# A change to a kernel

A Trainium2 kernel in raw Bass. Each change is traced through the code before it is run; then its result is given, and at the end why.

## The inputs

From the reference program:

~~~python
kernel_name = 'mk_adaln_ffn_d1_seqx_r4_ede8f9'
_drawn_inputs = setup_inputs
def setup_inputs(seed: int=0):
    np.random.seed(seed)
    _w = jnp.asarray
    def _rec_inputs():
        import jax
        import jax.numpy as jnp
        _rk = jax.random.key(seed)
        x = -0.000125 + 0.9999 * jax.random.normal(jax.random.fold_in(_rk, 1), (32, 256, 256), jnp.float32)
        _lenS = 256 - jax.random.randint(jax.random.fold_in(_rk, 7), (32,), 0, max(1, 256 // 4) + 1, jnp.int32)
        _lenS2 = 256 - jax.random.randint(jax.random.fold_in(_rk, 8), (32,), 0, max(1, 256 // 4) + 1, jnp.int32)
        cond_1024 = 0.00513981 + 1.0024 * jax.random.normal(jax.random.fold_in(_rk, 11), (32, 256), jnp.float32)
        return (x, cond_1024)
    x, cond_1024 = _rec_inputs()
    def _L0_cond_setup():
        import jax, jax.numpy as jnp
        import numpy as np
        IN_FEATURES = 256
        OUT_FEATURES = 256
        BATCH = 32
        SEQ = 256
        EPS = 1e-08
        key = jax.random.key(seed)
        k1, k2, k3 = jax.random.split(key, 3)
        Efou = jax.random.normal(k1, (BATCH, SEQ, IN_FEATURES), dtype=jnp.float32)
        y = jax.random.normal(k2, (BATCH, IN_FEATURES), dtype=jnp.float32)
        weight = jax.random.normal(k3, (IN_FEATURES, OUT_FEATURES), dtype=jnp.float32)
        return {'Efou': Efou, 'y': y, 'weight': weight}
    _L0_cond_all = _L0_cond_setup()
    _L0_cond_in = {k: v for k, v in _L0_cond_all.items() if k in ('weight',)}
    del _L0_cond_all
    def _L0_ffn_setup():
        import jax, jax.numpy as jnp
        import numpy as np
        B, S, D = (4, 512, 256)
        EXP = 4
        H = EXP * D
        E = 8
        TOP_K = 2
        key = jax.random.key(seed)
        ks = jax.random.split(key, 8)
        scale1 = 1.0 / np.sqrt(D)
        scale2 = 1.0 / np.sqrt(H)
        x = jax.random.normal(ks[0], (B, S, D), dtype=jnp.float32)
        W1 = jax.random.uniform(ks[1], (E, D, H), jnp.float32, -scale1, scale1)
        b1 = jax.random.uniform(ks[2], (E, H), jnp.float32, -scale1, scale1)
        W2 = jax.random.uniform(ks[3], (E, H, D), jnp.float32, -scale2, scale2)
        b2 = jax.random.uniform(ks[4], (E, D), jnp.float32, -scale2, scale2)
        Wr = jax.random.uniform(ks[5], (D, E), jnp.float32, -scale1, scale1)
        br = jax.random.uniform(ks[6], (E,), jnp.float32, -scale1, scale1)
        return {'input_emb': x, 'W1': W1, 'b1': b1, 'W2': W2, 'b2': b2, 'Wr': Wr, 'br': br}
    _L0_ffn_all = _L0_ffn_setup()
    _L0_ffn_in = {k: v for k, v in _L0_ffn_all.items() if k in ('W1', 'b1', 'W2', 'b2', 'Wr', 'br')}
    del _L0_ffn_all
    return {'x': x, 'cond_1024': cond_1024, 'L0_cond_weight': _L0_cond_in['weight'], 'L0_ffn_W1': _L0_ffn_in['W1'], 'L0_ffn_b1': _L0_ffn_in['b1'], 'L0_ffn_W2': _L0_ffn_in['W2'], 'L0_ffn_b2': _L0_ffn_in['b2'], 'L0_ffn_Wr': _L0_ffn_in['Wr'], 'L0_ffn_br': _L0_ffn_in['br']}
def setup_inputs(seed=0):
    import zlib
    import numpy as np
    out = dict(_drawn_inputs(seed))
    spreads = {}
    factors = {'L0_ffn_b1': 5.447, 'L0_ffn_b2': 4.419}
    for name, (base, spread) in spreads.items():
        noise = np.random.default_rng([zlib.crc32(name.encode()), seed]).standard_normal(out[name].shape)
        drawn = base * np.exp(spread * noise) if base else spread * noise
        out[name] = jnp.asarray(drawn.astype(out[name].dtype))
    for name, factor in factors.items():
        out[name] = (out[name] * factor).astype(out[name].dtype)
    return out
~~~

## The kernel

This version passes the check below. Parts that the changes do not touch are left out, as marked.

~~~python
import concourse.bass as bass
from concourse import mybir
from contextlib import ExitStack
def bass_adaln_moe_ffn(
    nc: bass.Bass,
    x: bass.AP,
    xT: bass.AP,
    condT: bass.AP,
    w: bass.AP,
    wT: bass.AP,
    wr: bass.AP,
    br: bass.AP,
# ... lines 13 to 17 left out
):
# ... lines 19 to 25 left out
    ds = bass.ds
    P = 128
    T, D = x.shape
    DC = D // P
    B = condT.shape[2]
    S = T // B
    ST = S // P
    NT = T // P
    E = br.shape[0]
    HC = b1.shape[2]
    NQ = experts.shape[1]
    CQ = HC // NQ
    QW = experts.shape[3]
    W1Q = DC * CQ * P
    TOPK = 2
    Q = (out.shape[0] - T) // P
    TB = Q * P
    UNITS = TOPK * T // P
    QB = 2
    TBT = QB * P
# ... lines 46 to 48 left out
    NSC = Q * NA + QB * (MAXB - NA)
# ... lines 50 to 55 left out
    LAG = 2
    LAG_WIDE = 3
    NHP = 3
    NHX = 4
    HP = 2
# ... lines 61 to 71 left out
    GT = U * ST
    NG = NT // GT
    HT = NT // 2
# ... lines 75 to 78 left out
    TG = P // JW
    NTG = NT // TG
    HG = NTG // 2
# ... lines 82 to 89 left out
    HPT = 3
# ... lines 91 to 102 left out
    with ctx:
        def sb(name, shape, dt, stack=ctx):
            return stack.enter_context(nc.sbuf_tensor(name, shape, dt))
        def sem(name):
            return ctx.enter_context(nc.semaphore(name))
# ... lines 108 to 117 left out
        b1_all = sb("b1_all", [P, E, HC], f32)
# ... lines 119 to 128 left out
        raw = [sb(f"raw{k}", [P, QW], f32) for k in range(NQ)]
# ... lines 130 to 132 left out
        w_parts = [sb(f"w_parts{k}", [P, 2, QW], f32r) for k in range(NQ // 2)]
# ... lines 134 to 158 left out
        before = sb("before", [P, P], bf16)
# ... lines 160 to 189 left out
        began = sb("began", [P, NQ], f32)
# ... lines 191 to 226 left out
        w_parts += [sb(f"w_parts{k}", [P, 2, QW], f32r, stage_b) for k in range(NQ // 2, NQ)]
        w_hi = [parts[:, 0, :] for parts in w_parts]
        w_lo = [parts[:, 1, :] for parts in w_parts]
        h = [sb(f"h{i}", [P, TB], f32, stage_b) for i in range(NHP)]
        h_hi = [sb(f"h_hi{i}", [P, TB], f32r, stage_b) for i in range(NHX)]
        h_lo = [sb(f"h_lo{i}", [P, TB], f32r, stage_b) for i in range(NHX)]
        z_hi = sb("z_hi", [P, DC, TB], f32r, stage_b)
        z_lo = sb("z_lo", [P, DC, TB], f32r, stage_b)
# ... lines 235 to 246 left out
        def x_slot(j):
            if j % NXS < U // XG:
                return x_buf[:, j % NXS]
            return raw[2 + j % NXS - U // XG][:].rearrange("p (c s) -> p c s", c=DC)
        psum = ctx.enter_context(nc.psum_tensor("psum", [P, 8, 512], f32))
        bank = [psum[:, i, :] for i in range(8)]
# ... lines 253 to 279 left out
        h_ps = [bank[i] for i in range(HPT)]
        y_ps = [bank[NHP + q] for q in range(Q)]
        zt_ps = [bank[NHP + Q + c] for c in range(DC)]
        zt_last = [bank[NHP - 1 + c][:, 0:P] for c in range(DC)]
# ... lines 284 to 329 left out
        s_negrow = sem("s_negrow")
        s_away = sem("s_away")
        s_rowhot = sem("s_rowhot")
        s_rowhot2 = sem("s_rowhot2")
        s_expert_bias = sem("s_expert_bias")
        s_part = sem("s_part")
        s_psb = sem("s_psb")
        s_tab = sem("s_tab")
        s_dec = sem("s_dec")
        s_early = sem("s_early")
        s_blocks = sem("s_blocks")
        s_idx_early = sem("s_idx_early")
        s_idx = sem("s_idx")
        s_raw = [sem(f"s_raw{k}") for k in range(NQ)]
        s_whi = sem("s_whi")
        s_wlo = sem("s_wlo")
        s_idxg = sem("s_idxg")
        s_idxp = sem("s_idxp")
        s_get = sem("s_get")
        s_first = [sem(f"s_first{q}") for q in range(Q)]
        s_hhi_act = sem("s_hhi_act")
        s_put = sem("s_put")
        s_zt = sem("s_zt")
        s_zhi = sem("s_zhi")
        s_zlo = sem("s_zlo")
        s_zt_part = sem("s_zt_part")
        s_zhi_part = sem("s_zhi_part")
        s_zlo_part = sem("s_zlo_part")
        s_rnext = sem("s_rnext")
        s_rcur = sem("s_rcur")
        s_b2r = sem("s_b2r")
        s_h1 = sem("s_h1")
        s_relu = sem("s_relu")
        s_hhi = sem("s_hhi")
        s_hlo = sem("s_hlo")
        s_h2 = sem("s_h2")
        s_rows_done = sem("s_rows_done")
# ... lines 367 to 372 stand in the diff
        N_BIAS = 2
        N_EARLY = 2
        N_BLOCKS = 5
        def back(c, n=NHP):
            return n if c >= n else c + 1 + (HC - 1 - c) % n
        def tiles_of(b, tail):
            return QB * b + MOVED if tail else Q * b
        def by_tile(a):
            return a.rearrange("p e n -> p n e")
        def last_of(eng):
            eng.wait_ge(s_blocks, N_BLOCKS)
            return eng.value_load(n_blocks[0:1, 1:2], min_val=NB_MIN - 1 - NA, max_val=MAXB - 1 - NA) + NA
        def row_hot_at(g):
            if g < HG:
                return early_row_hot[g][:]
            return row_hot[(LATE_DVE + LATE_ACT).index(g)][:]
        def is_early(b):
            return isinstance(b, int) and b < N1
        def row_of(b):
            return z_row[b % 2] if is_early(b) else z_row[0]
        def y_at(b):
            if isinstance(b, int) and b == NA - 1:
                return y_other
            return y[b % 2] if isinstance(b, int) and b < N1 - 1 else y[0]
        def rows_here(eng, b, tail=False):
            if tail:
                eng.wait_ge(s_get, b * (16 * QB) + 16 * (QB + MOVED - QB))
            elif isinstance(b, int) and b == 0:
                for q in range(Q):
                    eng.wait_ge(s_first[q], 16)
            else:
                eng.wait_ge(s_get, b * (16 * Q))
        def act_hi(b, c, tail=False):
            if tail:
                return c in TAIL_HI
            return isinstance(b, int) and b < N1 - 1 and c in ACT_HI
        def two_sums(b, tail):
# ... lines 410 to 414 left out
        def expert_of(eng, b):
# ... lines 416 to 420 left out
            return eng.value_load(block_expert[0:1, ds(b, 1)], min_val=0, max_val=E - 1)
        def segment_of(eng, b):
            if is_early(b):
                return eng.value_load(early_expert[0:1, b:b + 1], min_val=0, max_val=E - 1)
            return eng.value_load(block_segment[0:1, ds(b, 1)], min_val=0, max_val=NSEG - 1)
        block = ctx.enter_context(nc.Block())
        @block.sync
        def _(sp):
# ... lines 429 to 439 left out
            def store_z(g):
                sp.wait_ge(s_pick, (g + 1) * N_PICK)
                sp.dma_start(z_rows[ds(g * GT * P, GT * P), :].rearrange("(n p) z -> p n z", p=P),
                             z_of_group[g]).then_inc(s_zst[g], 16)
            def load_weights(e, k):
                sp.dma_start(raw[k][:], experts[e, k]).then_inc(s_raw[k], 16)
# ... lines 446 to 479 left out
            sp.dma_start(b1_all[:], b1).then_inc(s_expert_bias, 16)
# ... lines 481 to 491 left out
            for g in range(1, NSEG):
# ... lines 493 to 495 left out
                for k in range(NQ):
                    sp.wait_ge(s_raw[k], g * 16)
                    sp.wait_ge(s_wlo, b * NQ + k + 1)
# ... lines 499 to 501 left out
            for k in range(NQ):
                sp.wait_ge(s_raw[k], NSEG * 16)
        @block.gpsimd
        def _(pool):
# ... lines 506 to 535 left out
            def x_lo_of(b):
                pool.wait_ge(s_xhi, b + 1)
                pool.tensor_tensor(out=x_lo[b % NX][:], in0=x_s[b % NS][:], in1=x_hi[b % NX][:].bitcast(f32),
                                   op=ALU.subtract).then_inc(s_xlo, 1)
# ... lines 540 to 573 left out
            def gather(b, tail=False):
                tiles = QB if tail else Q
                pool.tensor_copy(idx_get[:, 0:tiles], idx_all[:, ds(tiles_of(b, tail), tiles)]).then_inc(s_idxg, 1)
# ... lines 577 to 596 left out
            def scatter_add(b, tail=False):
                tiles = QB if tail else Q
                pool.tensor_copy(idx_put[:, 0:tiles], idx_all[:, ds(tiles_of(b, tail), tiles)]).then_inc(s_idxp, 1)
# ... lines 600 to 648 left out
            pool.tensor_copy(idx_last[:, 0:QB], idx_all[:, ds(tiles_of(last, True), QB)]).then_inc(s_idx_last, 1)
# ... lines 650 to 656 left out
        def _(act):
# ... lines 658 to 695 left out
            def aways(n, r, g, half):
                if half == 0 and n >= 1:
                    act.wait_ge(s_rowhot2, n)
                for t in range(half * TG // 2, (half + 1) * TG // 2):
                    for k in range(TOPK):
                        act.activation(away[:, t, k, :], iota_row[:], ACT.Abs,
                                       bias=neg_row[:, k, (g - r * HG) * TG + t:(g - r * HG) * TG + t + 1]
                                       ).then_inc(s_away, 1)
            def row_hot_of(n):
                act.wait_ge(s_part, HG)
                act.wait_ge(s_away, (n + 1) * TG * TOPK)
                act.activation(row_hot_at(LATE_ACT[n]), away[:], ACT.Relu, bias=ones[:, 0:1],
# ... lines 708 to 715 left out
            def col_of_of(r, o, a):
                act.wait_ge(s_column, 2 * r + o + 1)
                tiles = slice(0, NT if r else HT)
                act.activation(col_of[:, tiles, a, :, o], by_tile(column[o][:, :, tiles]), ACT.Copy,
                               bias=float(o)).then_inc(s_colof, 1)
            def weights_hi(b, k, seg, fresh):
                act.wait_ge(s_raw[k], seg * 16 + 16)
                if not fresh:
                    act.wait_ge(s_h2, (b - 1) * HC + (k + 1) * CQ)
                act.activation(w_hi[k][:], raw[k][:], ACT.Copy).then_inc(s_whi, 1)
            def z_hi_of(b, fresh, width=TB):
                act.wait_ge(s_zt, b + 1)
                if not fresh:
                    act.wait_ge(s_h1, b * HC)
                for c in range(DC):
                    act.activation(z_hi[:, c, 0:width], zt_ps[c][:, 0:width], ACT.Copy).then_inc(s_zhi, 1)
            COPIES = ((0, 4), (0, 6), (1, 0), (1, 4))
            def copy_x(i):
                rows = T // INIT
                act.dma_start(out[ds(i * rows, rows), :], x[ds(i * rows, rows), :]).then_inc(s_init[i * 2 // INIT], 16)
            def second_half(b, c):
# ... lines 737 to 743 left out
                if (b, c) in ((3, 6), (5, 0)):
                    g = 2 if b == 3 else 3
                    act.wait_ge(s_latepick, N_PICK)
                    act.dma_start(z_rows[ds(g * GT * P, GT * P), :].rearrange("(n p) z -> p n z", p=P),
                                  z_of_group[g]).then_inc(s_zst[g], 16)
                if (b, c) == (5, 6):
                    act.wait_ge(s_negrow, 2)
                    aways(0, 1, LATE_ACT[0], 0)
                if (b, c) == (5, 7):
                    aways(0, 1, LATE_ACT[0], 1)
                if b in (6, 7) and c == 4:
                    hot_scaled(1, b - 6)
                if (b, c) == (6, 3):
                    row_hot_of(0)
                if (b, c) == (6, 6):
                    aways(1, 1, LATE_ACT[1], 0)
                if (b, c) == (6, 7):
                    aways(1, 1, LATE_ACT[1], 1)
                if (b, c) == (7, 3):
                    row_hot_of(1)
                if (b, c) == (7, 6):
                    aways(2, 1, LATE_ACT[2], 0)
                if (b, c) == (7, 7):
                    aways(2, 1, LATE_ACT[2], 1)
                if (b, c) == (8, 3):
                    row_hot_of(2)
                if b in (8, 9) and c == 4:
                    for g in range(BG):
                        partial_of(HG + (b - 8) * BG + g)
                if b == 9 and c in (6, 7):
                    col_of_of(1, 0, c - 6)
                if b == 10 and c in (3, 4):
                    col_of_of(1, 1, c - 3)
            def block_of_act(b, fresh, tail=False, final=False, known=None):
                wide = tail or is_early(b)
                width, n_h = (TBT, HPT) if tail else (TB, HP)
                if known is None:
                    e = expert_of(act, b)
                    seg = segment_of(act, b)
                    if not final:
# ... lines 784 to 790 stand in the diff
                    if act_hi(b, c, tail):
                        act.wait_ge(s_h2, b * HC + c + 1 - NHX)
                        act.activation(h_hi[c % NHX][:, 0:width], h_ps[c % n_h][:, 0:width], ACT.Relu,
                                       bias=b1_all[:, ds(e, 1), c]).then_inc(s_hhi_act, 1)
                    act.activation(h[c % NHP][:, 0:width], h_ps[c % n_h][:, 0:width], ACT.Relu,
                                   bias=b1_all[:, ds(e, 1), c]).then_inc(s_relu, 1)
                    if c == 0 and isinstance(b, int) and b < N1:
                        weights_hi(b, 2, seg, fresh)
                    if c == 1 and tail:
                        weights_hi(b, 3, seg, fresh)
                    if c == (2 if tail else 1):
                        act.wait_ge(s_rcur, b + 1)
                        for q in range(QB if tail else Q):
                            act.activation(b2_r[:, q, :], b2_all[:, ds(e, 1), :].rearrange("p a d -> p (a d)"),
                                           ACT.Copy, scale=r_cur[:, q:q + 1]).then_inc(s_b2r, 1)
                    if c == 2 and not tail:
                        weights_hi(b, 3, seg, fresh)
                    if c == (5 if wide else 4) and not final:
                        weights_hi(b + 1, 0, seg_next, False)
                    if c == 5 and not wide:
# ... lines 811 to 818 stand in the diff
                if not (isinstance(b, int) and b < N1 - 1):
                    weights_hi(b + 1, 2, seg_next, False)
            for b in range(HB, HB + NS - 1):
                act.wait_ge(s_zps, b - NS + 1)
                x_s_of(b)
            for b in range(HB, B - NZ):
                z_copy(b)
                if b in AT_SCALED:
                    hot_scaled(0, AT_SCALED.index(b))
                if b == AT_PARTS:
                    for g in range(BG):
                        partial_of(g)
                if b == AT_COLUMN:
                    break
                act.wait_ge(s_zps, b)
                x_s_of(b + NS - 1)
                if b == HB:
                    exps(1)
            for a in range(2):
                col_of_of(0, 0, a)
            for g in range(BG, HG):
                partial_of(g)
            x_s_of(B - 1)
            act.wait_ge(s_early, N_EARLY)
            seg_first = segment_of(act, 0)
            weights_hi(0, 0, seg_first, True)
            weights_hi(0, 1, seg_first, True)
            z_copy(B - 3)
            z_copy(B - 2)
            seg_second = segment_of(act, 1)
            act.wait_ge(s_bias, N_BIAS * 16)
            act.wait_ge(s_expert_bias, 2 * 16)
            act.wait_ge(s_zt_part, 1)
            for c in range(DC):
                act.activation(z_hi[:, c, 0:FIRST_ROWS], zt_ps[c][:, 0:FIRST_ROWS], ACT.Copy).then_inc(s_zhi_part, 1)
            act.wait_ge(s_zt, 1)
            for c in range(DC):
                act.activation(z_hi[:, c, FIRST_ROWS:TB], zt_last[c], ACT.Copy).then_inc(s_zhi, 1)
# ... lines 857 to 866 left out
        def _(dve):
# ... lines 868 to 877 left out
            def w_m_lo(u):
                for c in range(DC):
                    dve.tensor_tensor(out=w_m[u][:, 1, c, 0:D], in0=w_sb[:, c, :],
                                      in1=w_m[u][:, 0, c, 0:D].bitcast(f32), op=ALU.subtract).then_inc(s_w, 1)
# ... lines 882 to 905 left out
            for c in range(DC):
# ... lines 907 to 909 left out
                dve.tensor_tensor(out=m_all[:, 1, c, :], in0=m_ps[c][:, 0:HB * E],
                                  in1=m_all[:, 0, c, :].bitcast(f32), op=ALU.subtract).then_inc(s_w, 1)
# ... lines 912 to 928 left out
            def pick_step(n, g):
                if g < 2:
                    width, tiles, zs = GT, slice(g * GT, (g + 1) * GT), z_of_group[g]
                    tie, rest, prefer_g = tie_ps, rest_ps, prefer_ps
                    counted, base = s_pick, g * N_PICK
                else:
                    width, tiles, zs = HT, slice(HT, NT), z_all[:]
                    tie, rest = tie_late[:], rest_late[:]
                    counted, base = s_latepick, 0
                logit_g, expo_g = logit[:, 0:width], expo[:, 0:width]
# ... lines 939 to 941 left out
                prefer_all = prefer[:].unsqueeze(1).to_broadcast([P, width, E])
                def over_e(a):
                    return a[:, 0:width].unsqueeze(2).to_broadcast([P, width, E])
                if n == 1:
# ... lines 946 to 951 left out
                    bias = bias_ps if g < 2 else br_rep[:].unsqueeze(1).to_broadcast([P, width, E])
                    ins = dve.tensor_tensor(out=rest, in0=scores, in1=bias, op=ALU.add)
                else:
                    dve.wait_ge(counted, base + n - 1)
                if n == 2:
                    ins = dve.tensor_reduce(top[:, 0:width], rest, AX.X, ALU.max)
                if n == 3:
                    ins = dve.tensor_tensor(out=logit_g, in0=rest, in1=over_e(top), op=ALU.subtract)
# ... lines 960 to 963 left out
                if n == 5:
                    ins = dve.tensor_reduce(best[:, 0:width], tie, AX.X, ALU.max)
# ... lines 966 to 970 left out
                if n == 8:
                    ins = dve.tensor_reduce(top2[:, 0:width], rest, AX.X, ALU.max)
# ... lines 973 to 976 left out
                if n == 11:
                    ins = dve.tensor_reduce(best2[:, 0:width], rest, AX.X, ALU.max)
# ... lines 979 to 987 left out
                if n == 15:
                    ins = dve.tensor_reduce(total2[:, 0:width], rest, AX.X, ALU.add)
                if n == 16:
                    ins = dve.reciprocal(inv2[:, 0:width], total2[:, 0:width])
# ... lines 992 to 1002 left out
            def position(n, r):
# ... lines 1004 to 1013 left out
                if n == 2:
                    signal(dve.tensor_tensor(out=ahead[:] if r else ahead_ps, in0=incl[r][:], in1=total_ps,
                                             op=ALU.subtract), s_place)
# ... lines 1017 to 1032 left out
                if n == 9:
                    dve.scalar_tensor_tensor(out=neg_row[:], in0=over[:, 0], scalar=float(P), in1=place[:],
                                             op0=ALU.mult, op1=ALU.subtract).then_inc(s_negrow, 1)
# ... lines 1036 to 1055 left out
            def full_blocks(n):
# ... lines 1057 to 1068 left out
                if n == 5:
                    signal(dve.tensor_tensor(out=full_from[:], in0=ends[:, 0:E], in1=full_ps, op=ALU.subtract), s_block)
# ... lines 1071 to 1078 left out
            def early_experts():
                for k in range(NQ):
                    dve.memset(began[:, k:k + 1], 0.0).then_inc(s_wlo, 1)
# ... lines 1082 to 1155 left out
            def second_half(n):
# ... lines 1157 to 1193 left out
                if n == 36:
                    last(s_block)
                    dve.tensor_tensor(out=late_e[:], in0=nb_e[:], in1=full_e[:], op=ALU.subtract).then_inc(s_block, 1)
# ... lines 1197 to 1207 left out
                if n == 37:
                    last(s_block)
                    dve.tensor_tensor_scan(given_to[:], ones[:, 0:E], give[:], 0.0, ALU.mult, ALU.add).then_inc(s_block, 1)
                    signal(dve.tensor_tensor(out=late_e[:], in0=late_e[:], in1=give[:], op=ALU.subtract), s_block)
# ... lines 1212 to 1228 left out
                if n == 39:
                    last(s_block)
                    signal(dve.tensor_tensor(out=late_e[:], in0=ends[:, E:2 * E], in1=ends[:, E - 1:2 * E - 1],
                                             op=ALU.subtract), s_block)
# ... lines 1233 to 1236 left out
                    dve.tensor_tensor(out=jump[:], in0=ends[:, E - 1:2 * E - 1], in1=ends[:, 0:E],
                                      op=ALU.subtract).then_inc(s_block, 1)
# ... lines 1239 to 1245 left out
                if n == 40:
# ... lines 1247 to 1256 left out
                    signal(dve.scalar_tensor_tensor(out=begin[:], in0=ends[:, 2 * E - 1:NSEG - 1], scalar=float(QB), in1=whole_q[:],
                                                    op0=ALU.mult, op1=ALU.subtract), s_block)
# ... lines 1259 to 1262 left out
                    signal(dve.scalar_tensor_tensor(out=jump_tail[:], in0=jump_tail[:], scalar=float(MOVED), in1=jump[:],
                                                    op0=ALU.add, op1=ALU.subtract), s_block)
# ... lines 1265 to 1288 left out
                if n == 54:
                    last(s_block)
                    dve.tensor_scalar(block_segment[:], ended[:], float(NSEG - 1), None, ALU.min).then_inc(s_blocks, 1)
                    dve.wait_ge(s_blocks, 4)
                    dve.tensor_single_scalar(block_expert[:], block_segment[:], E - 1, op=ALU.bitwise_and).then_inc(s_blocks, 1)
                if n == 56:
                    dve.wait_ge(s_colps, 2)
                    step(dve.tensor_copy(col_j[:], col_ps[:]), s_colj)
                if 57 <= n <= 60:
                    some = slice((n - 57) * BG, (n - 56) * BG)
                    dve.tensor_tensor(out=col_hot[:, some, :],
                                      in0=iota_col[:].unsqueeze(1).to_broadcast([P, BG, NSC]),
                                      in1=col_j[:, some].unsqueeze(2).to_broadcast([P, BG, NSC]),
                                      op=ALU.is_equal).then_inc(s_colhot, 1)
                if n == 61:
                    dve.wait_ge(s_tab, 2)
                    signal(dve.scalar_tensor_tensor(out=free_id[:], in0=table_ps, scalar=0.0, in1=spare[:, 0:NSC],
                                                    op0=ALU.is_equal, op1=ALU.mult), s_block)
                if n == 62:
                    last(s_block)
                    dve.scalar_tensor_tensor(out=idx_all[:, 0:NSC], in0=free_id[:], scalar=-1.0, in1=table_ps,
                                             op0=ALU.add, op1=ALU.add).then_inc(s_idx, 1)
                    dve.tensor_scalar(idx_all[:, NSC:NSC + Q], spare[:, NSC:NSC + Q], -1.0, None, ALU.add).then_inc(s_idx, 1)
            TURN = ({2: (1, 2), 4: (3,), 5: (4, 5)},
                    {2: (6, 7, 8), 4: (9, 10), 5: (11, 12)},
                    {2: (13,), 4: (14, 15), 5: (16, 17)},
                    {2: (18, 19), 4: (20, 21), 5: (22, 23)},
                    {2: (24, 25, 26), 4: (27,), 5: (28,), 6: (29,)},
                    {2: (30,), 4: (34, 35), 5: (31,)},
                    {2: (32,), 4: (33,), 5: (36, 37)},
                    {2: (38,), 4: (39,), 5: (40,)},
                    {2: (41, 42), 4: (43,), 5: (44, 45)},
                    {2: (46, 47), 4: (48,), 5: (49, 50)},
                    {2: (51,), 4: (52,), 5: (53,), 6: (54,)},
                    {2: (56, 57), 4: (58,), 5: (59, 60)},
                    {2: (61, 62)})
            def weights_lo(b, k):
# ... lines 1326 to 1331 stand in the diff
                    dve.tensor_tensor(out=z_lo[:, c, 0:width], in0=zt_ps[c][:, 0:width], in1=z_hi[:, c, 0:width].bitcast(f32),
                                      op=ALU.subtract).then_inc(s_zlo, 1)
            def take_weights(b, fresh, tail=False, known=None):
                tiles = QB if tail else Q
                e = expert_of(dve, b) if known is None else known
                rows_here(dve, b, tail)
                if not fresh:
                    dve.wait_ge(s_rcur, b)
                dve.tensor_copy(r_next[:, 0:tiles],
                                row_of(b)[:, 0:tiles, ds(e + D, 1)].rearrange("p q a -> p (q a)")).then_inc(s_rnext, 1)
            def y_of(b, counted=s_y, tail=False):
                tiles = QB if tail else Q
                dve.wait_ge(s_b2r, tiles_of(b + 1, tail))
                if tail and isinstance(b, int) and b == NA:
                    dve.wait_ge(s_put, NA * (16 * Q))
                elif tail:
                    dve.wait_ge(s_put, b * (16 * QB) + 16 * (Q + MOVED))
                else:
                    dve.wait_ge(s_put, (b if isinstance(b, int) and b < N1 - 1 else b + 1) * (16 * Q))
                def low_sum(q):
                    dve.scalar_tensor_tensor(out=b2_r[:, q, :], in0=y_ps[q][:, D:2 * D], scalar=r_cur[:, q:q + 1],
                                             in1=b2_r[:, q, :], op0=ALU.mult, op1=ALU.add).then_inc(s_low_sum, 1)
                def whole_sum(q):
                    dve.scalar_tensor_tensor(out=y_at(b)[:, q, :], in0=y_ps[q][:, 0:D], scalar=r_cur[:, q:q + 1],
                                             in1=b2_r[:, q, :], op0=ALU.mult, op1=ALU.add).then_inc(counted, 1)
                two = two_sums(b, tail)
                for q in range(tiles):
                    if q < tiles - 1:
                        dve.wait_ge(s_rows_done, b * (tiles - 1) + q + 1 + (NA * (Q - QB) if tail else 0))
                    else:
                        dve.wait_ge(s_h2, (b + 1) * HC)
                    if not two:
                        whole_sum(q)
                        continue
                    low_sum(q)
                    if q >= 1:
                        dve.wait_ge(s_low_sum, (b - N1 + 1) * Q + q)
                        whole_sum(q - 1)
                if two:
                    dve.wait_ge(s_low_sum, (b - N1 + 2) * Q)
                    whole_sum(tiles - 1)
            def weights_of_block(b, fresh, tail=False):
                dve.wait_ge(s_rnext, b + 1)
                if not fresh:
                    dve.wait_ge(s_y, tiles_of(b, tail))
                dve.tensor_copy(r_cur[:], r_next[:]).then_inc(s_rcur, 1)
            def block_of_dve(b, fresh, tail=False, final=False):
                width = TBT if tail else TB
                wide = tail or is_early(b)
                after_tail = tail and not (isinstance(b, int) and b == NA)
                if after_tail:
                    given = sum(c in TAIL_HI for c in (HC - 2, HC - 1))
                else:
                    given = sum(act_hi(b - 1, c) for c in (HC - 2, HC - 1)) if isinstance(b, int) and b >= 1 else 0
                if not fresh:
                    y_of(b - 1, s_y, after_tail)
# ... lines 1388 to 1393 stand in the diff
                    if act_hi(b, c, tail):
                        dve.wait_ge(s_hhi_act, hhi_act(b, c, tail))
                        given += 1
                    else:
                        dve.tensor_copy(h_hi[i][:, 0:width], h[c % NHP][:, 0:width]).then_inc(s_hhi, 1 + given)
                        given = 0
# ... lines 1400 to 1408 stand in the diff
                    if c == (6 if wide else 4) and not final:
                        weights_lo(b + 1, 0)
                    if c == 5 and not wide:
                        weights_lo(b + 1, 1)
# ... lines 1413 to 1420 stand in the diff
            e_first = expert_of(dve, 0)
            dve.wait_ge(s_first[0], 16)
            weights_lo(0, 0)
            weights_lo(0, 1)
            for c in range(DC):
                dve.wait_ge(s_zhi_part, c + 1)
                dve.tensor_tensor(out=z_lo[:, c, 0:FIRST_ROWS], in0=zt_ps[c][:, 0:FIRST_ROWS],
                                  in1=z_hi[:, c, 0:FIRST_ROWS].bitcast(f32), op=ALU.subtract).then_inc(s_zlo_part, 1)
            for c in range(DC):
                dve.wait_ge(s_zhi, c + 1)
                dve.tensor_tensor(out=z_lo[:, c, FIRST_ROWS:TB], in0=zt_last[c],
                                  in1=z_hi[:, c, FIRST_ROWS:TB].bitcast(f32), op=ALU.subtract).then_inc(s_zlo, 1)
            take_weights(0, True, known=e_first)
            for b in range(N1):
                block_of_dve(b, b == 0)
            with dve.Fori(N1, NA) as b:
                block_of_dve(b, False)
            block_of_dve(NA, False, True)
            block_of_dve(NA + 1, False, True)
            last_block = last_of(dve)
            with dve.Fori(NA + 2, last_block) as b:
                block_of_dve(b, False, True)
            block_of_dve(last_block, False, True, True)
            y_of(last_block, s_y_last, True)
            dve.wait_ge(s_put, last_block * (16 * QB) + 16 * (Q + MOVED + QB))
            dve.tensor_copy(r_cur[:], r_next[:]).then_inc(s_rcur, 1)
        @block.tensor
        def _(pe):
            pe.wait_ge(s_ys, 3)
            for oc in range(DC):
                for c in range(DC):
                    ins = pe.matmul(d_ps[:, oc * B:(oc + 1) * B], w2_sb[:, c, oc * P:(oc + 1) * P], ys2[:, c, :],
                                    start=(c == 0), stop=(c == DC - 1))
            ins.then_inc(s_sum, 1)
            pe.wait_ge(s_const, N_CONST)
            pe.wait_ge(s_d, 5)
            for c in range(DC):
# ... lines 1458 to 1530 left out
            def table(r):
                groups, width = (NTG, NSC) if r else (HG, NSC1)
                pe.wait_ge(s_colhot, 1 + 4 * r)
                for g in range(groups):
                    pe.wait_ge(s_psb, g + 1)
                    ins = pe.matmul(table_ps[:, 0:width], partial[:, g * P:(g + 1) * P], (col_hot if r else col_hot_early)[:, g, :],
# ... lines 1537 to 1554 left out
            pe.wait_ge(s_whi, 1)
# ... lines 1556 to 1560 left out
                    pe.wait_ge(s_hot2, 2 * TOPK)
                    for g in range(HG, HG + BG):
                        parts(1, g)
                if (b, c) == (8, 6):
                    for g in range(HG + BG, NTG):
                        parts(1, g)
                if (b, c) == (10, 6):
                    pe.wait_ge(s_psb, NTG)
                    columns(1)
                if (b, c) == (11, 7):
                    table(1)
            def transpose_tile(b, q, c):
                return pe.transpose(zt_ps[c][:, q * P:(q + 1) * P].bitcast(f32r),
                                    row_of(b)[:, q, c * P:(c + 1) * P].bitcast(f32r), ident_r[:])
            def transpose_z(b, tail=False):
                rows_here(pe, b, tail)
                for c in range(DC):
                    for q in range(QB if tail else Q):
                        ins = transpose_tile(b, q, c)
                ins.then_inc(s_zt, 1)
            def w1(part, c, dc):
                o = dc * CQ * P + (c % CQ) * P
                return part[c // CQ][:, o:o + P]
            def w2(part, c):
                o = W1Q + (c % CQ) * D
                return part[c // CQ][:, o:o + D]
            def first_product(b, c, fresh, tail):
                width, n_h = (TBT, HPT) if tail else (TB, HP)
                if c % CQ == 0:
                    pe.wait_ge(s_wlo, (b + 1) * NQ + c // CQ + 1)
                if not (fresh and c < HP):
                    pe.wait_ge(s_relu, b * HC + c + 1 - (back(c, HPT) if tail else HP))
                hp = h_ps[c % n_h][:, 0:width]
                for dc in range(DC):
                    if c == 0:
                        pe.wait_ge(s_zlo, b * DC + dc + 1)
                    pe.matmul(hp, w1(w_hi, c, dc), z_hi[:, dc, 0:width], start=(dc == 0), stop=False)
# ... lines 1598 to 1603 stand in the diff
                yp = y_ps[q][:, 0:D]
                if two:
                    o = W1Q + (c % CQ) * D
                    both = y_ps[q][:, 0:2 * D].rearrange("p (k d) -> p k d", k=2)
                    if c == 0:
                        pe.matmul(both, hi, w_parts[c // CQ][:, :, o:o + D], start=True, stop=False)
                        return pe.matmul(yp, lo, w2(w_hi, c), start=False, stop=False)
                    pe.matmul(yp, lo, w2(w_hi, c), start=False, stop=False)
                    return pe.matmul(both, hi, w_parts[c // CQ][:, :, o:o + D], start=False, stop=(c == HC - 1))
                pe.matmul(yp, hi, w2(w_hi, c), start=(c == 0), stop=False)
                pe.matmul(yp, hi, w2(w_lo, c), start=False, stop=False)
                return pe.matmul(yp, lo, w2(w_hi, c), start=False, stop=(c == HC - 1))
            def second_product(b, c, fresh, tail):
                tiles = QB if tail else Q
                pe.wait_ge(s_hlo, b * HC + c + 1)
                if c == 0 and fresh:
                    pe.wait_ge(s_zcopy, B - HB)
                if c == 0 and not fresh:
                    pe.wait_ge(s_y, tiles_of(b, tail))
                for q in range(tiles):
                    ins = rows_of_product(c, q, two_sums(b, tail))
                    if c == HC - 1 and q < tiles - 1:
                        ins.then_inc(s_rows_done, 1)
                ins.then_inc(s_h2, 1)
# ... lines 1628 to 1634 stand in the diff
                        elif c == HC - 1:
                            ins.then_inc(s_rows_done, 1)
            def block_of_pe(b, fresh, tail=False, final=False, at_rows=4):
                lag = LAG_WIDE if tail or is_early(b) else LAG
# ... lines 1639 to 1646 stand in the diff
                if final:
                    last_products(b, lag)
                    return
                for c in range(HC - lag, HC):
                    second_product(b, c, fresh, tail)
            pe.wait_ge(s_first[0], 16)
            project_plain(B - 1, range(1))
            pe.wait_ge(s_zcopy, B - HB - 1)
            for q in range(Q - 1):
                pe.wait_ge(s_first[q], 16)
                for c in range(DC):
                    ins = transpose_tile(0, q, c)
            ins.then_inc(s_zt_part, 1)
            pe.wait_ge(s_first[Q - 1], 16)
            for c in range(DC):
                ins = pe.transpose(zt_last[c].bitcast(f32r), row_of(0)[:, Q - 1, c * P:(c + 1) * P].bitcast(f32r),
                                   ident_r[:])
            ins.then_inc(s_zt, 1)
            project_plain(B - 1, range(1, ST))
            for b in range(N1):
                block_of_pe(b, b == 0)
            with pe.Fori(N1, NA) as b:
                block_of_pe(b, False)
            last = last_of(pe)
            block_of_pe(NA, False, True)
            block_of_pe(NA + 1, False, True, at_rows=6)
            with pe.Fori(NA + 2, last) as b:
                block_of_pe(b, False, True)
            block_of_pe(last, False, True, True)
def kernel(**inputs):
    import numpy as _np
    import concourse.bacc as _bacc
    from concourse import mybir as _mybir
    from concourse.bass_utils import run_bass_kernel_spmd as _run
    P = 128
    Q = 3
    a = {k: _np.asarray(v) for k, v in inputs.items()}
    x = a["x"]
    B, S, D = x.shape
    w = a["L0_cond_weight"]
    W1, W2 = a["L0_ffn_W1"], a["L0_ffn_W2"]
    E, _, H = W1.shape
    HC, DC, NQ = H // P, D // P, 4
    q1 = W1.reshape(E, DC, P, NQ, H // NQ).transpose(0, 3, 2, 1, 4).reshape(E, NQ, P, -1)
    q2 = W2.reshape(E, NQ, HC // NQ, P, D).transpose(0, 1, 3, 2, 4).reshape(E, NQ, P, -1)
    arrays = {
# ... lines 1693 to 1700 left out
        "b1": a["L0_ffn_b1"].reshape(E, HC, P).transpose(2, 0, 1),
        "b2": a["L0_ffn_b2"],
    }
    NT = B * S // P
# ... lines 1705 to 1716 left out
~~~

## The check

Each version is built for the chip and then run in the instruction-level simulator with its race detector on. The run must end, and the outputs must be finite and agree with the reference within bounds. A version can fail by a data race, a semaphore race, a deadlock, NaN or inf, wrong values, a read of memory that it has not written, or a refusal by the build. The simulator fills memory that was never written with NaN and refuses most reads of bytes that still belong to an earlier tile.

## Change 1, to the kernel above

~~~diff
--- before.py
+++ after.py
@@ -367,6 +367,11 @@
         s_low_sum = sem("s_low_sum")
         s_idx_last = sem("s_idx_last")
         s_y_last = sem("s_y_last")
+        s_wlo_first = sem("s_wlo_first")
+        s_h1_tile = sem("s_h1_tile")
+        s_hhi_tile = sem("s_hhi_tile")
+        s_relu_tile = sem("s_relu_tile")
+        s_hlo_tile = sem("s_hlo_tile")
         s_y = sem("s_y")
         N_CONST = 20
         N_FOLD = 2
@@ -784,7 +789,23 @@
                         seg_next = segment_of(act, b + 1)
                 else:
                     e, seg, seg_next = known
+                def first_tile_of_last(c):
+                    act.wait_ge(s_h1_tile, 1)
+                    act.wait_ge(s_hlo, b * HC + c + 1 - back(c))
+                    act.wait_ge(s_h2, b * HC + c + 1 - NHX)
+                    act.activation(h_hi[c % NHX][:, 0:P], h_ps[c % n_h][:, 0:P], ACT.Relu,
+                                   bias=b1_all[:, ds(e, 1), c]).then_inc(s_hhi_tile, 1)
+                    act.activation(h[c % NHP][:, 0:P], h_ps[c % n_h][:, 0:P], ACT.Relu,
+                                   bias=b1_all[:, ds(e, 1), c]).then_inc(s_relu_tile, 1)
+                    act.wait_ge(s_h1_tile, 2)
+                    act.activation(h_hi[c % NHX][:, P:width], zt_ps[0][:, 0:P], ACT.Relu,
+                                   bias=b1_all[:, ds(e, 1), c]).then_inc(s_hhi_tile, 1)
+                    act.activation(h[c % NHP][:, P:width], zt_ps[0][:, 0:P], ACT.Relu,
+                                   bias=b1_all[:, ds(e, 1), c]).then_inc(s_relu_tile, 1)
                 for c in range(HC):
+                    if final and c == HC - 1:
+                        first_tile_of_last(c)
+                        return
                     act.wait_ge(s_h1, b * HC + c + 1)
                     if not (fresh and c < NHP):
                         act.wait_ge(s_hlo, b * HC + c + 1 - back(c))
@@ -811,8 +832,6 @@
                         weights_hi(b + 1, 1, seg_next, False)
                     if is_early(b):
                         second_half(b, c)
-                if final:
-                    return
                 z_hi_of(b + 1, False, width)
                 if wide:
                     weights_hi(b + 1, 1, seg_next, False)
@@ -1326,6 +1345,13 @@
                 dve.wait_ge(s_whi, b * NQ + k + 1)
                 dve.tensor_tensor(out=w_lo[k][:], in0=raw[k][:], in1=w_hi[k][:].bitcast(f32),
                                   op=ALU.subtract).then_inc(s_wlo, 1)
+            def w1_lo(b, k):
+                dve.wait_ge(s_whi, b * NQ + k + 1)
+                dve.tensor_tensor(out=w_lo[k][:, 0:W1Q], in0=raw[k][:, 0:W1Q], in1=w_hi[k][:, 0:W1Q].bitcast(f32),
+                                  op=ALU.subtract).then_inc(s_wlo_first, 1)
+            def w2_lo(k):
+                dve.tensor_tensor(out=w_lo[k][:, W1Q:], in0=raw[k][:, W1Q:], in1=w_hi[k][:, W1Q:].bitcast(f32),
+                                  op=ALU.subtract).then_inc(s_wlo, 1)
             def z_lo_of(b, width=TB):
                 for c in range(DC):
                     dve.wait_ge(s_zhi, b * DC + c + 1)
@@ -1388,6 +1414,17 @@
                 weights_of_block(b, fresh, tail)
                 for c in range(HC):
                     i = c % NHX
+                    if final and c == HC - 1:
+                        dve.wait_ge(s_relu_tile, 1)
+                        dve.wait_ge(s_hhi_tile, 1)
+                        dve.wait_ge(s_h2, b * HC + c + 1 - NHX)
+                        dve.tensor_tensor(out=h_lo[i][:, 0:P], in0=h[c % NHP][:, 0:P], in1=h_hi[i][:, 0:P].bitcast(f32),
+                                          op=ALU.subtract).then_inc(s_hlo_tile, 1)
+                        dve.wait_ge(s_relu_tile, 2)
+                        dve.wait_ge(s_hhi_tile, 2)
+                        dve.tensor_tensor(out=h_lo[i][:, P:width], in0=h[c % NHP][:, P:width],
+                                          in1=h_hi[i][:, P:width].bitcast(f32), op=ALU.subtract).then_inc(s_hlo_tile, 1)
+                        return
                     dve.wait_ge(s_relu, b * HC + c + 1)
                     if not (fresh and c < NHX):
                         dve.wait_ge(s_h2, b * HC + c + 1 - NHX)
@@ -1400,9 +1437,13 @@
                         dve.wait_ge(s_hhi, b * HC + c + 1)
                     dve.tensor_tensor(out=h_lo[i][:, 0:width], in0=h[c % NHP][:, 0:width], in1=h_hi[i][:, 0:width].bitcast(f32),
                                       op=ALU.subtract).then_inc(s_hlo, 1)
-                    if c == (0 if tail else 1):
+                    if final and c in (0, 2):
+                        w1_lo(b, 2 + c // 2)
+                    elif final and c in (1, 3):
+                        w2_lo(2 + c // 2)
+                    if c == (0 if tail else 1) and not final:
                         weights_lo(b, 2)
-                    if c == (2 if tail else 3):
+                    if c == (2 if tail else 3) and not final:
                         weights_lo(b, 3)
                     if c == (4 if fresh else 3) and not final:
                         take_weights(b + 1, False, tail)
@@ -1413,8 +1454,6 @@
                     if isinstance(b, int) and b < len(TURN):
                         for n in TURN[b].get(c, ()):
                             second_half(n)
-                if final:
-                    return
                 z_lo_of(b + 1, width)
                 if wide:
                     weights_lo(b + 1, 1)
@@ -1598,6 +1637,22 @@
                     pe.matmul(hp, w1(w_hi, c, dc), z_lo[:, dc, 0:width], start=False, stop=False)
                     ins = pe.matmul(hp, w1(w_lo, c, dc), z_hi[:, dc, 0:width], start=False, stop=(dc == DC - 1))
                 ins.then_inc(s_h1, 1)
+            def first_product_of_last(b, c):
+                if c // CQ >= 2 and c % CQ == 0:
+                    pe.wait_ge(s_wlo_first, c // CQ - 1)
+                elif c % CQ == 0:
+                    pe.wait_ge(s_wlo, (b + 1) * NQ + c // CQ + 1)
+                pe.wait_ge(s_relu, b * HC + c + 1 - back(c, HPT))
+                by_tiles = ((0, P), (P, TBT)) if c == HC - 1 else ((0, TBT),)
+                for lo, hi in by_tiles:
+                    hp = zt_ps[0][:, 0:P] if lo else h_ps[c % HPT][:, 0:hi]
+                    for dc in range(DC):
+                        if c == 0:
+                            pe.wait_ge(s_zlo, b * DC + dc + 1)
+                        pe.matmul(hp, w1(w_hi, c, dc), z_hi[:, dc, lo:hi], start=(dc == 0), stop=False)
+                        pe.matmul(hp, w1(w_hi, c, dc), z_lo[:, dc, lo:hi], start=False, stop=False)
+                        ins = pe.matmul(hp, w1(w_lo, c, dc), z_hi[:, dc, lo:hi], start=False, stop=(dc == DC - 1))
+                    ins.then_inc(s_h1_tile if c == HC - 1 else s_h1, 1)
             def rows_of_product(c, q, two=False):
                 hi = h_hi[c % NHX][:, q * P:(q + 1) * P]
                 lo = h_lo[c % NHX][:, q * P:(q + 1) * P]
@@ -1628,7 +1683,12 @@
             def last_products(b, lag):
                 for q in range(QB):
                     for c in range(HC - lag, HC):
-                        pe.wait_ge(s_hlo, b * HC + c + 1)
+                        if c % CQ == 0:
+                            pe.wait_ge(s_wlo, (b + 1) * NQ + c // CQ + 1)
+                        if c == HC - 1:
+                            pe.wait_ge(s_hlo_tile, q + 1)
+                        else:
+                            pe.wait_ge(s_hlo, b * HC + c + 1)
                         ins = rows_of_product(c, q)
                         if q == QB - 1:
                             ins.then_inc(s_h2, 1)
@@ -1639,8 +1699,13 @@
                 for c in range(HC):
                     if c == (4 if fresh else at_rows if tail else 2) and not final:
                         transpose_z(b + 1, tail)
-                    first_product(b, c, fresh, tail)
+                    if final:
+                        first_product_of_last(b, c)
+                    else:
+                        first_product(b, c, fresh, tail)
                     if c >= lag:
+                        if final and c - lag == 4:
+                            pe.wait_ge(s_wlo, (b + 1) * NQ + 3)
                         second_product(b, c - lag, fresh, tail)
                     if is_early(b):
                         second_half(b, c)
~~~

### Trace

1. The diff, hunk by hunk.
 - Semaphores: five new ones, `s_wlo_first`, `s_h1_tile`, `s_hhi_tile`, `s_relu_tile`, `s_hlo_tile`.
 - ACT: `first_tile_of_last` replaces chunk `c == HC - 1` of the final block and returns. It reads `h_ps[c % n_h][:, 0:P]` and `zt_ps[0][:, 0:P]`, and writes `h_hi` and `h`.
 - ACT: the old `if final: return` after the loop goes.
 - DVE: `w1_lo` and `w2_lo` split `weights_lo` at column `W1Q`.
 - DVE: the last chunk of the final block makes `h_lo` in two halves and returns.
 - DVE: the final block calls the split at c = 0..3; the old return goes.
 - PE: `first_product_of_last` is new, with its last chunk in two tiles, the second in `zt_ps[0]`.
 - PE: `last_products` waits on `s_wlo` and `s_hlo_tile`.
 - PE: `block_of_pe` calls the new product, and waits on `s_wlo` before `second_product` of chunk 4.

2. Constants. The kernel has H = 1024 and D = 256, so HC = 8, DC = 2, NQ = 4, CQ = 2, W1Q = 512 and QW = 1024. Q = 3 and QB = 2 give TB = 384 and TBT = 256. `h_ps` is banks 0 to 2, `y_ps` banks 3 to 5, `zt_ps` banks 6 and 7. Let b be the last block; it is a tail block, so lag = 3 and `n_h` = 3.

3. Do the `s_wlo` totals survive the split? `early_experts` adds 4 at the start, so part k of block b is counted at (b+1)*4+k+1. Parts 0 and 1 of the last block come from block b-1 (c = 6, and after its loop). In the final block c = 0 gives `s_wlo_first` 1, c = 1 gives `s_wlo` (b+1)*4+3, c = 2 gives `s_wlo_first` 2, c = 3 gives `s_wlo` (b+1)*4+4. The total is unchanged, with DVE the only writer of both. The sync queue's `sp.wait_ge(s_wlo, b * NQ + k + 1)` therefore still finds its value; `w2_lo` raises it after `w1_lo` on the same strict-FIFO queue, so the earlier read of `raw[k]` is behind it too.

4. Does `w2_lo`, with no wait of its own, read finished data? `w1_lo(b, k)` waits `s_whi` >= b*4+k+1 earlier on DVE. Part 2 of `w_hi` was made at the end of block b-1 on ACT, part 3 at c = 1 of the final block. Both ACT writes are counted, and the wait holds for every later DVE instruction. The two column ranges, 0:512 and 512:1024, do not overlap.

5. Can either half overwrite weights in use? ACT's `weights_hi` waits `s_h2` >= (b-1)*8+(k+1)*2, so for k = 2 second products through chunk 5 of block b-1 are finished, and for k = 3 all 8. DVE comes after that through `s_whi`. Neither part is still being read.

6. PE reads of the split weights. c = 0 and c = 2 wait `s_wlo` for parts 0 and 1. c = 4 waits `s_wlo_first` >= 1 and c = 6 waits >= 2, which cover the `w1` columns, all below 512. Second products of chunks 0 to 3 use parts 0 and 1. Chunk 4 runs at c = 7 after `pe.wait_ge(s_wlo, (b + 1) * NQ + 3)`; chunk 5 follows it on the same queue. Chunks 6 and 7 run in `last_products`, where c = 6 waits for (b+1)*4+4. Each part's `w2` columns have a wait ahead of the first read.

7. Bank reuse in `first_product_of_last`. `back(0, 3)` is 2, giving `s_relu` >= b*8-1, which is chunk 6 of block b-1, the last user of bank 0. c = 1 gives b*8 (chunk 7, bank 1); c = 2 gives b*8-2 (chunk 5, bank 2). c = 7 gives b*8+5, chunk 4, the last user of bank 1. Where ACT reads a bank twice, the `s_relu` read is the later one on its FIFO.

8. Is bank 6 free for the second tile? The last block's transposes were issued in block b-1. DVE's `z_lo_of` reads `zt_ps[c]` after `s_zhi`, hence after ACT's read, and raises `s_zlo`. PE waits `s_zlo` >= b*2+dc+1 at c = 0, before c = 7 writes bank 6. The final block issues no `transpose_z`. So the bank has no other user. The PSUM page of the Trainium skill says `first_mm` clears bits over one bank; each tile starts its own group in its own bank, 1 and 6, so neither disturbs the other, nor the open `y_ps` groups in banks 3 and 4.

9. Bank collisions at c = 7. ACT reads bank 1 after `s_h1_tile` 1 while PE writes bank 6, then banks 3 and 4. ACT reads bank 6 after `s_h1_tile` 2, when PE has finished there. No engine pair meets in one bank. The shapes also agree: columns 128:256 of `z_hi` are 128 wide, and so is `zt_ps[0][:, 0:P]`.

10. ACT destinations. `h_hi[3]` was last used by chunk 3: `s_h2` >= b*8+4 says its second product is over, and `s_hlo` >= b*8+5 says DVE has read it. `h[1]` was last used by chunk 4; the same `s_hlo` wait covers it, `back(7)` being 3. ACT writing f32r with Relu and a bias pointer from PSUM is the form the `act_hi` branch uses, legal for that engine.

11. DVE's last chunk. The first half waits `s_relu_tile` 1 and `s_hhi_tile` 1, and the second waits 2 of each; ACT raises each in queue order, two per semaphore, so no other increment can meet them. The `h_lo[3]` overwrite is behind `s_h2` >= b*8+4. PE's `s_hlo_tile` >= q+1 orders both `h_lo` and, through DVE's wait, the ACT-written `h_hi` for row tile q.

12. Who still needs the counts no longer raised? `s_h1`, `s_relu` and `s_hlo` stop one short, and so does `s_hhi_act`, whose chunk 7 wait on DVE is now one on `s_hhi_tile`. Printed waiters for the (b+1)*8 value of the first three would be a following block or the old `last_products`; there is no following block and `last_products` now uses `s_hlo_tile`. A pending `given` is dropped with no later reader of `s_hhi`. `s_b2r` is raised at c = 2, before the return. ACT's lines after 857 and the Pool ending are left out.

13. Deadlock. PE c = 4 needs DVE c = 0; PE c = 6 needs DVE c = 2, which needs ACT c = 1, which needs only block b-1. DVE c = 4 needs second product 0, issued at PE c = 3. At c = 7 ACT and DVE need `s_h2` b*8+4, raised by second product 3 at PE c = 6. PE's chunk 4 needs `s_hlo` b*8+5, from DVE c = 4. Row tile 1 needs ACT's second half, fed by a product already issued. `y_of` then waits `s_rows_done` and `s_h2` (b+1)*8, both still raised. Nothing loops back.

14. Values. Each half accumulates the same three products over both dc; `first_product_of_last` keeps start on the first and stop on the last. Row-tile order in `last_products` is unchanged.

15. Weighing. The riskiest new access is PE's write into bank 6 at c = 7, closed by `pe.wait_ge(s_zlo, b * DC + dc + 1)` at c = 0. The next is `w2_lo` feeding chunk 4, closed by the wait before `second_product`. No fault was found in the printed lines; a pass is forecast, with the unseen endings the remaining doubt.

Verdict before the run: it passes the check (chance of passing: 91 in 100).

### Result

The version passed the check.

## Why change 1 passed

A near version failed with a data race:

~~~text
PsumBankConflict: PSUM bank conflict (core 0): Activation READ(psum) and the earlier PE WRITE(psum) both use PSUM bank 1, partitions 0-31, and nothing orders them: the earlier instruction is PE instruction #5522 and engine Activation is only synchronized with PE instructions through #5516.
Prior Instruction I-9905 :  PE Matmult out=[dt.float32@psum_set+640:[[4096, 128], [1, 128]]] in=[dt.float32r@z_hi_set+512:[[768, 128], [1, 128]], dt.float32r@w_parts3_set+1408:[[2048, 128], [1, 128]]] start_tensor_calc=False stop_tensor_calc=True tile_size=(128, 128) tile_position=(0, 0)  update:S[s_h1_tile]++1
[cut]
~~~

From that version to this one:

~~~diff
--- before.py
+++ after.py
@@ -799,7 +799,7 @@
                                    bias=b1_all[:, ds(e, 1), c]).then_inc(s_relu_tile, 1)
                     act.wait_ge(s_h1_tile, 2)
-                    act.activation(h_hi[c % NHX][:, P:width], h_ps[c % n_h][:, P:width], ACT.Relu,
+                    act.activation(h_hi[c % NHX][:, P:width], zt_ps[0][:, 0:P], ACT.Relu,
                                    bias=b1_all[:, ds(e, 1), c]).then_inc(s_hhi_tile, 1)
-                    act.activation(h[c % NHP][:, P:width], h_ps[c % n_h][:, P:width], ACT.Relu,
+                    act.activation(h[c % NHP][:, P:width], zt_ps[0][:, 0:P], ACT.Relu,
                                    bias=b1_all[:, ds(e, 1), c]).then_inc(s_relu_tile, 1)
                 for c in range(HC):
@@ -1646,5 +1646,5 @@
                 by_tiles = ((0, P), (P, TBT)) if c == HC - 1 else ((0, TBT),)
                 for lo, hi in by_tiles:
-                    hp = h_ps[c % HPT][:, lo:hi]
+                    hp = zt_ps[0][:, 0:P] if lo else h_ps[c % HPT][:, 0:hi]
                     for dc in range(DC):
                         if c == 0:
~~~

The riskiest place is the last chunk, c = 7, of the final block. Its first product is split into two row tiles, and ACT may start on tile 1 after `act.wait_ge(s_h1_tile, 1)` while PE is still computing tile 2.

`hp = zt_ps[0][:, 0:P] if lo else h_ps[c % HPT][:, 0:hi]` keeps this safe. Tile 1 is in bank 1 and tile 2 in bank 6, so ACT's early reads and PE's later writes never share a bank. Bank 6 is free because `pe.wait_ge(s_zlo, b * DC + dc + 1)` at c = 0 follows the last reads of `zt_ps`. ACT then reads bank 6 after `s_h1_tile` reaches 2.

The near version kept both tiles in `h_ps[c % HPT]`. Its message names PE #5522, writing at `psum_set+640`, column 128 of bank 1, and updating `s_h1_tile`. ACT was synchronized only through #5516. Tile 2 is six matmuls, so #5516 is likely the end of tile 1, and the Activation read likely that of `h_ps[c % n_h][:, 0:P]`.

The rule comes from the message and from the Trainium skill's PSUM page: guard PSUM by bank and quadrant, not by address, so disjoint columns do not help. In the kernel before the change, one `s_h1` increment followed the whole product.

On a chip. No chip run of this version is shown, and a pass in the simulator leaves that open.

The trace in hindsight. Steps 8 and 9 decided it: bank 6 is free by `s_zlo`, and the ACT reads of banks 1 and 6 never meet a PE write.

Step 13 is false where it says ACT c = 1 "needs only block b-1". That trip waits `act.wait_ge(s_h1, b * HC + c + 1)`, b*8+2, which the final block's own first product of chunk 1 raises. PE issues it before c = 6, so no cycle forms.

Step 12 left ACT's ending and the Pool ending unseen; the pass settles for the simulator that they do not need the counts no longer raised.

To carry over. When a PSUM product is split so that another engine reads one part while PE still writes the next, check that the parts lie in different banks, and that the borrowed bank's last reader is ordered before the first write.
